# Packed table places and register handling in the super-tile accumulation, with reordered PE and DVE work at the start of the tail phase

A Trainium2 kernel in raw Bass, reviewed for correctness before it was run.

## The reference

~~~python
import numpy as np
import jax
import jax.numpy as jnp
def _softmax(x, axis=-1):
    return jax.nn.softmax(x, axis=axis)
def _gelu(x):
    return jax.nn.gelu(x, approximate=True)
def _silu(x):
    return jax.nn.silu(x)
def _sigmoid(x):
    return jax.nn.sigmoid(x)
def _layernorm(x, axis=-1, eps=1e-05):
    m = jnp.mean(x, axis=axis, keepdims=True)
    v = jnp.var(x, axis=axis, keepdims=True)
    return (x - m) / jnp.sqrt(v + eps)
def _scatter_add(tgt, idx, src, axis=0):
    return tgt.at[idx].add(src)
def _segment_sum(src, seg, n):
    return jax.ops.segment_sum(src, seg, n)
kernel_name = 'mk_gnn_resnorm_d1_gnn_r8_c74cbb'
def setup_inputs(seed: int=0):
    np.random.seed(seed)
    _w = jnp.asarray
    def _rec_inputs():
        import jax
        import jax.numpy as jnp
        _gk = jax.random.key(seed)
        x = -0.0003713 + 1 * jax.random.normal(jax.random.fold_in(_gk, 1), (6250, 256), jnp.float32)
        src = jax.random.randint(jax.random.fold_in(_gk, 2), (100000,), 0, 6250, jnp.int32)
        dst = jnp.minimum((6250 * jax.random.uniform(jax.random.fold_in(_gk, 3), (100000,)) ** 2.0).astype(jnp.int32), 49999)
        _o = jnp.argsort(dst, stable=True)
        src = src[_o]
        dst = dst[_o]
        edge_attr_64 = 0.000189758 + 1.00013 * jax.random.normal(jax.random.fold_in(_gk, 12), (100000, 64), jnp.float32)
        return (x, src, dst, edge_attr_64)
    x, src, dst, edge_attr_64 = _rec_inputs()
    def _L0_gnn_setup():
        import jax, jax.numpy as jnp
        import numpy as np
        N_NODES = 6250
        N_EDGES = 100000
        NODE_IN = 256
        EDGE_OUT = 64
        GLOBAL_IN = 128
        NODE_OUT = 256
        HIDDEN = 512
        N_GRAPHS = 64
        key = jax.random.key(seed)
        ks = jax.random.split(key, 8)
        x = jax.random.normal(ks[0], (N_NODES, NODE_IN), dtype=jnp.float32)
        edge_index = jax.random.randint(ks[1], (2, N_EDGES), 0, N_NODES, dtype=jnp.int64)
        edge_attr = jax.random.normal(ks[2], (N_EDGES, EDGE_OUT), dtype=jnp.float32)
        u = jax.random.normal(ks[3], (N_GRAPHS, GLOBAL_IN), dtype=jnp.float32)
        batch = jnp.sort(jax.random.randint(ks[4], (N_NODES,), 0, N_GRAPHS, dtype=jnp.int64))
        in_dim = NODE_IN + EDGE_OUT + GLOBAL_IN
        b1s = 1.0 / np.sqrt(in_dim)
        b2s = 1.0 / np.sqrt(HIDDEN)
        W1 = jax.random.uniform(ks[5], (in_dim, HIDDEN), dtype=jnp.float32, minval=-b1s, maxval=b1s)
        b1 = jnp.zeros((HIDDEN,), dtype=jnp.float32)
        W2 = jax.random.uniform(ks[6], (HIDDEN, NODE_OUT), dtype=jnp.float32, minval=-b2s, maxval=b2s)
        b2 = jnp.zeros((NODE_OUT,), dtype=jnp.float32)
        return {'x': x, 'edge_index': edge_index, 'edge_attr': edge_attr, 'u': u, 'batch': batch, 'W1': W1, 'b1': b1, 'W2': W2, 'b2': b2}
    _L0_gnn_all = _L0_gnn_setup()
    _L0_gnn_in = {k: v for k, v in _L0_gnn_all.items() if k in ('u', 'W1', 'b1', 'W2', 'b2')}
    del _L0_gnn_all
    return {'x': x, 'src': src, 'dst': dst, 'edge_attr_64': edge_attr_64, 'L0_gnn_u': _L0_gnn_in['u'], 'L0_gnn_W1': _L0_gnn_in['W1'], 'L0_gnn_b1': _L0_gnn_in['b1'], 'L0_gnn_W2': _L0_gnn_in['W2'], 'L0_gnn_b2': _L0_gnn_in['b2']}
def reference(x, src, dst, edge_attr_64, L0_gnn_u, L0_gnn_W1, L0_gnn_b1, L0_gnn_W2, L0_gnn_b2):
    import jax
    import jax.numpy as jnp
    def _L0_gnn_ref(x, edge_index, edge_attr, u, batch, W1, b1, W2, b2):
        import jax, jax.numpy as jnp
        import numpy as np
        N_NODES = 6250
        N_EDGES = 100000
        NODE_IN = 256
        EDGE_OUT = 64
        GLOBAL_IN = 128
        NODE_OUT = 256
        HIDDEN = 512
        N_GRAPHS = 64
        n = x.shape[0]
        src = edge_index[0]
        sums = jax.ops.segment_sum(edge_attr, src, num_segments=n)
        counts = jax.ops.segment_sum(jnp.ones((edge_attr.shape[0],), edge_attr.dtype), src, num_segments=n)
        edge_attr_agg = sums / jnp.maximum(counts, 1.0)[:, None]
        u_expanded = u[batch]
        combined = jnp.concatenate([x, edge_attr_agg, u_expanded], axis=1)
        h = jax.nn.relu(combined @ W1 + b1)
        return h @ W2 + b2
    edge_index = jnp.stack([src, dst])
    batch0 = jnp.zeros((6250,), jnp.int32)
    x = _layernorm(x + _L0_gnn_ref(x, edge_index, edge_attr_64, L0_gnn_u, batch0, L0_gnn_W1, L0_gnn_b1, L0_gnn_W2, L0_gnn_b2), axis=-1)
    return x
_drawn_inputs = setup_inputs
def setup_inputs(seed=0):
    import zlib
    import numpy as np
    out = dict(_drawn_inputs(seed))
    spreads = {'L0_gnn_b1': (0.0, 0.1), 'L0_gnn_b2': (0.0, 0.1)}
    factors = {}
    for name, (base, spread) in spreads.items():
        noise = np.random.default_rng([zlib.crc32(name.encode()), seed]).standard_normal(out[name].shape)
        drawn = base * np.exp(spread * noise) if base else spread * noise
        out[name] = jnp.asarray(drawn.astype(out[name].dtype))
    for name, factor in factors.items():
        out[name] = (out[name] * factor).astype(out[name].dtype)
    return out
~~~

## The kernel before

This version passed the check below.

Parts that the change does not touch are left out, as marked.

~~~python
from contextlib import ExitStack
import concourse.bass as bass
from concourse import mybir
F32 = mybir.dt.float32
F32R = mybir.dt.float32r
BF16 = mybir.dt.bfloat16
I16 = mybir.dt.int16
I32 = mybir.dt.int32
U32 = mybir.dt.uint32
U16 = mybir.dt.uint16
U8 = mybir.dt.uint8
ALU = mybir.AluOpType
ACT = mybir.ActivationFunctionType
AX = mybir.AxisListType
P = 128
NODES, DIM = 6250, 256
EDGES, FEAT = 100000, 64
HID = 512
EPS = 1e-5
NP = 125
COLS = NODES // NP
BUCKETS = COLS // 2
ROW = FEAT + 1
XPART = 112
KX = DIM // P
KH = HID // P
FULL = EDGES // P
PART_ROWS = EDGES - FULL * P
BT = 3
CB = 6
CT = BT * CB
PITCH = [FEAT + 2 * h for h in range(3)]
PLANE_AT = CT * PITCH[1]
EDGE_COLS = 2 * PLANE_AT + CT * PITCH[2]
CHUNKS = -(-(FULL + 1) // CT)
TILES = CHUNKS * CT
BATCHES = CHUNKS * CB
HALF_S = CB // 2
HALF_C = CHUNKS // 2
GROUP = 4
SLOTS = GROUP
assert (BT * P + BUCKETS * (GROUP - 1)) // GROUP <= P
MOST_GROUPS = (BT * P + BUCKETS * (GROUP - 1)) // GROUP
PLANE = FEAT + 2
PART = 3 * PLANE
NODE = PLANE + FEAT
GROW = SLOTS * PART
LAST_EDGES = [sum(P if t < FULL - (CHUNKS - 1) * CT else PART_ROWS if t == FULL - (CHUNKS - 1) * CT else 0
                  for t in range(s, CT, CB)) for s in range(CB)]
MOST_ROWS = (CHUNKS - 1) * CB * MOST_GROUPS + sum((n + BUCKETS * (GROUP - 1)) // GROUP for n in LAST_EDGES)
SUPERS = (MOST_ROWS + BUCKETS * (P - 1)) // P
SUPER_PAIRS = -(-SUPERS // 2)
ZERO_SUPER = 2 * SUPER_PAIRS
TRASH = (ZERO_SUPER + 2) * P
TRASH_SLOTS = CB
ZTRASH = TRASH + TRASH_SLOTS * P
CLEARS = BUCKETS + 1
SORT_ROWS = ZTRASH + CLEARS * P
SPARE = P - MOST_GROUPS
SUPER_COLS = -(-SUPERS // P)
PLACES = SLOTS * P
OWN = 1024
assert MOST_GROUPS * GROUP < OWN
E1 = BUCKETS + 1
SOON = 24
MAGIC = 12582912.0
CLEAR_BATCHES = BATCHES - SOON
CLEAR_LAST = CLEARS * P - (SPARE - 1) * CLEAR_BATCHES
assert 0 < CLEAR_LAST <= CLEAR_BATCHES
FAR = 1.0e6
FAR_ROW = 65000.0
BIN = BUCKETS * CT
TILE_BIN = BUCKETS * CB
BANK_COLS = 512 // ROW
PAIR_BANKS = -(-BUCKETS // BANK_COLS)
BANKS = 2 * PAIR_BANKS
PSUM_BUFS = 3
PAIR_BUFS = 8
HOT_BUFS = 4
BODY = 2 * PAIR_BUFS
SUP_TURNS = SUPER_PAIRS // PAIR_BUFS
PLACES_AT_ONCE = 4
assert 2 * SUPER_PAIRS - SUP_TURNS * BODY <= PLACES_AT_ONCE
ACT_SLOT = SLOTS - 1
ACT_OF = 4
ACT_TURN = BODY // ACT_OF * (ACT_OF - 1)
def act_slots(k):
    return k // ACT_OF * (ACT_OF - 1) + min(k % ACT_OF, ACT_OF - 1)
TURN = 3
TURNS = CHUNKS // TURN
assert CHUNKS == TURNS * TURN + 2
X_FIRST = 3
WHERE_CHUNK = 30
X_LAST = COLS - CHUNKS - X_FIRST
LOOK = 11
LOOKS = -(-(BATCHES - SOON) // LOOK)
assert LOOKS + 3 <= CHUNKS
X_COLS = 10
X_PIECES = COLS // X_COLS
X_PIECE = X_COLS * DIM
B2_AHEAD = 3
Z_BUFS = 3
assert X_PIECES * X_COLS == COLS and X_COLS % 2 == 0 and X_COLS // 2 >= B2_AHEAD
STEPS = COLS // 2
PAIR = 10
PAIRS = STEPS // PAIR
NW = 2 * NP
def build(nc, x, src, attr, u, w1, b1, w2, b2, out):
    sorted_rows = nc.dram_tensor("sorted_rows", [SORT_ROWS, GROW], BF16, kind="Internal").ap()
    first_d = nc.dram_tensor("first_d", [BATCHES, E1], U8, kind="Internal").ap()
    jump_d = nc.dram_tensor("jump_d", [BATCHES, E1], U16, kind="Internal").ap()
    clear_d = nc.dram_tensor("clear_d", [CLEARS * P], U32, kind="Internal").ap()
    where_d = nc.dram_tensor("where_d", [2, SUPER_COLS * P], I32, kind="Internal").ap()
    src_main = src[0:FULL * P].rearrange("(p t) -> p t", p=P)
    attr_main = attr[0:FULL * P, :].rearrange("(p t) f -> p (t f)", p=P)
    x_v = x.rearrange("(p c) d -> p (c d)", p=NP)
    out_v = out.rearrange("(p c) d -> p (c d)", p=NP)
    ctx = ExitStack()
    edge_ctx = ExitStack()
    with ctx:
        def sb(name, shape, dt=F32):
            return ctx.enter_context(nc.sbuf_tensor(name, shape, dt))
        def edge_sb(name, shape, dt=F32):
            return edge_ctx.enter_context(nc.sbuf_tensor(name, shape, dt))
        def pb(name, shape, dt=F32):
            return ctx.enter_context(nc.psum_tensor(name, shape, dt))
        def sem(name):
            return ctx.enter_context(nc.semaphore(name))
        where_row = sb("where_row", [1, 2 * SUPER_COLS * P], I32)
        ident = sb("ident", [P, P])
        b2_all = sb("b2_all", [P, DIM])
        eps_col = sb("eps_col", [P, 1])
        node_of = sb("node_of", [P, 2 * P], I16)
        pre = sb("pre", [P, COLS * HID // P * NP])
        stats = sb("stats", [P, 2, 2, 6])
        mv = sb("mv", [P, 2, 2, 2])
        std = sb("std", [P, 2, 2])
        rstd = sb("rstd", [P, 2, 2])
# ... lines 139 to 181 left out
        sscan = [edge_sb(f"sscan{a}", [P, E1]) for a in range(2)]
        jump = edge_sb("jump", [P, CB, E1], U16)
        zrow = edge_sb("zrow", [P, CLEARS])
        zlimit = edge_sb("zlimit", [P, BUCKETS])
        passed = edge_sb("passed", [P, SUPER_COLS, BUCKETS])
        bucket_at = edge_sb("bucket_at", [P, SUPER_COLS])
        bank_at = edge_sb("bank_at", [P, SUPER_COLS])
        column = edge_sb("column", [P, SUPER_COLS])
        beyond = edge_sb("beyond", [P, SUPER_COLS])
        where = edge_sb("where", [P, 2, SUPER_COLS], I32)
        chosen = edge_sb("chosen", [P, SOON * E1])
        edge_ctx.close()
        def plane(a, h):
            return attr_buf[a][:, h * PLANE_AT:h * PLANE_AT + CT * PITCH[h]].rearrange("p (t f) -> p t f", f=PITCH[h])
        def parts(a, t):
            halves = attr_buf[a][:, :].bitcast(BF16)
            return bass.AP(halves.tensor, 2 * t * FEAT + 1,
                           [list(halves.ap[0]), [2 * (PLANE_AT + 2 * t), 3], [2, PLANE]])
        H_AT = (COLS * KH * NP * 4 - CHUNKS * BIN * 2) // 4
        in_bucket = pre[:, H_AT:COLS * KH * NP].bitcast(BF16)
        def scratch(at, n):
            return perm_all[:, at * TILES:at * TILES + n]
        src_i = scratch(0, TILES).bitcast(I32)
# ... lines 205 to 210 left out
        EARLY = X_FIRST * KH * NP
        def early(at, n):
            return pre[:, EARLY + at:EARLY + at + n]
        w1u = early(0, HID)
# ... lines 215 to 220 left out
        made_at = EARLY + HID + X_FIRST * DIM
        def making(at, n):
            return pre[:, made_at + at:made_at + at + n]
        groups = making(0, TILE_BIN).rearrange("p (s b) -> p s b", s=CB)
# ... lines 225 to 235 left out
        sup_pair = [h_ctx.enter_context(nc.sbuf_tensor(f"sup{k}", [P, 2, SLOTS, PART], BF16)) for k in range(PAIR_BUFS)]
        sup = [sup_pair[k // 2][:, k % 2, :, :] for k in range(BODY)]
        onehot = [h_ctx.enter_context(nc.sbuf_tensor(f"onehot{k}", [P, SLOTS, 2 * P], BF16)) for k in range(HOT_BUFS)]
        apart = [h_ctx.enter_context(nc.sbuf_tensor(f"apart{k}", [P, 2 * P], BF16)) for k in range(2)]
# ... lines 240 to 245 left out
        ps = pb("ps", [P, 8 * 512])
        def bank(k, n=512, at=0):
            return ps[:, k * 512 + at:k * 512 + at + n]
        count_p = bank(0, BIN)
        before_p = bank(1, CB * BUCKETS).rearrange("p (s b) -> p s b", s=CB)
        total_p = bank(2, BUCKETS)
        slot_p = [[bank(2 * a + r // 2, PART, r % 2 * 256) for r in range(SLOTS)] for a in range(PSUM_BUFS)]
        slots_p = [ps[:, 2 * a * 512:2 * a * 512 + SLOTS * 256].rearrange("p (r w) -> p r w", w=256)[:, :, 0:PART]
                   for a in range(PSUM_BUFS)]
        xt_p = [bank(6, KX * NP), bank(0, KX * NP)]
        rank_p = bank(6, BIN)
        bias_p = bank(5, KH)
        pre_p = [bank(7, KH * NP), bank(1, KH * NP)]
        table_p = [bank(k, min(BANK_COLS, BUCKETS - k // 2 * BANK_COLS) * ROW) for k in range(BANKS)]
        h_p = [ps[:, 2 * b * 512:(2 * b + 2) * 512] for b in range(2)]
        y_p = [bank(4 + b) for b in range(2)]
        aggt_p = [bank(6 + b, NW) for b in range(2)]
        s_fill = sem("s_fill")
        s_const = sem("s_const")
        s_clear = sem("s_clear")
        s_src = sem("s_src")
        s_node = sem("s_node")
        s_bucket = sem("s_bucket")
        s_count = sem("s_count")
# ... lines 270 to 337 left out
        PSUM_FREE = PSUM_BUFS
        PERM_FREE = CB
        CONSTS = 18 + SLOTS
        SUP_FREE = BODY
        block = ctx.enter_context(nc.Block())
        @block.sync
        def _(sp):
# ... lines 345 to 402 left out
            for half in range(2):
                turn(3 + half)
                sp.dma_start(w1e_raw[half * FEAT:(half + 1) * FEAT, :], w1[DIM:DIM + FEAT, :]).then_inc(s_w2, 16)
            for k in range(KH):
                turn(5 + k)
                sp.dma_start(w2_raw[:, k * DIM:(k + 1) * DIM], w2[k * P:(k + 1) * P, :]).then_inc(s_w2, 16)
            with sp.Fori(5 + KH, TURNS) as m:
                turn(m)
            sp.wait_ge(s_where, 2)
            with nc.allow_non_contiguous_dma(reason="three values per partition"):
                sp.dma_start(where_d.rearrange("w (p k) -> p w k", k=SUPER_COLS), where[:, :, :]).then_inc(s_where_out, 16)
            sp.wait_ge(s_sorted, (CHUNKS - 1 - TURN) * CB + PERM_FREE)
            load_attr(0, CHUNKS - 2)
            sp.wait_ge(s_sorted, (CHUNKS - TURN) * CB + PERM_FREE)
            full = FULL - (CHUNKS - 1) * CT
            sp.dma_start(attr_buf[1][:, 0:full * FEAT], attr_main[:, (CHUNKS - 1) * CT * FEAT:FULL * FEAT]
                         ).then_inc(s_attr[1], 16)
            sp.dma_start(attr_buf[1][0:PART_ROWS, full * FEAT:(full + 1) * FEAT], attr[FULL * P:EDGES, :]
                         ).then_inc(s_attr[1], 16)
            sp.wait_ge(s_where_out, 16)
            sp.dma_start(where_row[:, :], where_d.rearrange("w i -> (w i)").unsqueeze(0)).then_inc(s_where_in, 16)
            for c in range(TURNS * TURN, CHUNKS + X_LAST):
                sp.wait_ge(s_xt_p, c - TURN + 1 + X_FIRST)
                load_x(c % TURN, c)
            sp.wait_ge(s_where_in, 16)
            row_regs = [sp.alloc_register(f"row_reg{k}") for k in range(PAIR_BUFS)]
            def find_rows(m, count=PAIR_BUFS):
                sp.load(row_regs[0:count], where_row[0:1, bass.ds(m * PAIR_BUFS + SUPER_COLS * P, count)])
            def super_turn(m, count=PAIR_BUFS, found=False):
                if not found:
                    find_rows(m, count)
                for k in range(count):
                    at = sp.snap(row_regs[k], min_val=0, max_val=ZERO_SUPER * P)
                    sp.wait_ge(s_added, m * BODY + (2 * k + 2))
                    sp.dma_start(sup_pair[k][:, :, :, :].rearrange("p s r w -> p s (r w)"),
                                 sorted_rows[bass.ds(at, 2 * P), :].rearrange("(s p) w -> p s w", p=P)
                                 ).then_inc(s_sup[k], 16)
# ... lines 440 to 462 left out
        def _(pool):
# ... lines 464 to 480 left out
            nc.gpsimd.memset(group_size[:, :], 0.0).then_inc(s_const, 1)
            nc.gpsimd.memset(zeros[:, :], 0.0).then_inc(s_const, 1)
            nc.gpsimd.memset(eps_col[:, :], EPS).then_inc(s_const, 1)
            nc.gpsimd.iota(lane_i[:, :], pattern=[[0, 1]], base=0, channel_multiplier=1).then_inc(s_const, 1)
# ... lines 485 to 487 left out
            nc.gpsimd.iota(ztrash_i[:, :], pattern=[[P, CLEARS]], base=ZTRASH, channel_multiplier=1).then_inc(s_const, 1)
            nc.gpsimd.iota(super_i[:, :], pattern=[[1, SUPER_COLS]], base=0, channel_multiplier=SUPER_COLS).then_inc(s_const, 1)
            for r in range(SLOTS):
                nc.gpsimd.iota(place_of[:, r * P:(r + 1) * P], pattern=[[GROUP, P]], base=r - OWN,
# ... lines 492 to 662 left out
        def _(pe):
# ... lines 664 to 690 left out
            def transpose_first(d):
                transpose_x(d, x_first[0:NP, d * DIM:(d + 1) * DIM])
            def count(c):
                return nc.tensor.matmul(count_p[0:CHUNKS, :], one_chunk[:, CHUNKS - 1 - c:2 * CHUNKS - 1 - c],
                                        in_bucket[:, c * BIN:(c + 1) * BIN], start=(c == 0), stop=(c == CHUNKS - 1))
# ... lines 696 to 702 left out
            for c in range(HALF_C, CHUNKS):
                last = count(c)
            last.then_inc(s_count, 1)
            first_layer_x(1)
            transpose_first(2)
# ... lines 708 to 712 left out
            for k in range(CB - 1):
                last = nc.tensor.matmul(
                    before_p[0:CHUNKS, k + 1:CB, :], ones[0:CHUNKS, 0:CHUNKS],
                    groups_b[0:CHUNKS, k, :].unsqueeze(1).to_broadcast([CHUNKS, CB - 1 - k, BUCKETS]),
                    start=False, stop=(k == CB - 2))
            last.then_inc(s_prefix, 1)
            def rank(c):
                hots = in_bucket[:, bass.ds(c * BIN, BIN)]
# ... lines 721 to 725 left out
                nc.tensor.matmul(rank_p.rearrange("p (t n) -> p t n", t=BT),
                                 group_size[:, bass.ds(c, 1)].to_broadcast([P, P]), begin,
                                 start=False, stop=True).then_inc(s_rank_p, 1)
            def sort_batch(c, a, s):
                pe.wait_ge(s_perm, c * CB + (s + 1))
# ... lines 731 to 733 left out
                for r in range(SLOTS):
                    for t in range(BT):
                        places = perm[s][:, t, r * P:(r + 1) * P]
                        last = nc.tensor.matmul(slot_p[s % PSUM_BUFS][r].rearrange("p (h f) -> p h f", f=PLANE), places,
                                                parts(a, t * CB + s), start=(t == 0 and r % 2 == 0),
                                                stop=(t == BT - 1 and r % 2 == 1))
                last.then_inc(s_sorted, 1)
            def chunk(c, m, a, ranks=True, first=False):
                pe.wait_ge(s_aux, c + 1)
                for s in range(CB - 2):
                    sort_batch(c, a, s)
                pe.wait_ge(s_pos, c + 2 if ranks else CHUNKS)
                if first:
                    pe.wait_ge(s_x[a], m * 32 + 32)
                    transpose_x(c + X_FIRST, x_stage[a][0:NP, :])
                first_layer_x(c + X_FIRST)
                following = (a + 1) % TURN
                pe.wait_ge(s_x[following], m * 32 + (32 if following else 64))
                transpose_x(c + (1 + X_FIRST), x_stage[following][0:NP, :])
                sort_batch(c, a, CB - 2)
# ... lines 754 to 783 left out
            for k in range(2, BANKS - 2):
                clear_table(k)
            first_layer_x(COLS - 1, (X_LAST - 1) % 2, others=1)
            clear_table(0)
            clear_table(BANKS - 2)
            pe.wait_ge(s_pre, COLS)
            clear_table(1 if X_LAST % 2 else BANKS - 1)
            pe.wait_ge(s_pre, COLS + 1)
            clear_table(BANKS - 1 if X_LAST % 2 else 1)
            pe.wait_ge(s_where_in, 16)
            table_regs = [pe.alloc_register(f"table_reg{k}") for k in range(BODY)]
            last_regs = [pe.alloc_register(f"last_reg{k}") for k in range(PLACES_AT_ONCE)]
            def find_tables(regs, at):
                pe.load(regs, where_row[0:1, bass.ds(at, PLACES_AT_ONCE)])
            def super_turn(m, regs, count=BODY):
                for k in range(count):
                    at = pe.snap(regs[k], donate=k >= PLACES_AT_ONCE, min_val=0, max_val=(PAIR_BANKS - 1) * 1024 + (BANK_COLS - 1) * ROW)
                    makers = 1 if k % ACT_OF == ACT_OF - 1 else 2
                    pe.wait_ge(s_hot[k % HOT_BUFS], makers)
                    pe.sem_inc(s_hot[k % HOT_BUFS], -makers)
                    for r in range(SLOTS):
                        for h in range(2):
                            for part, width in ((0, FEAT), (1, FEAT), (2, ROW)):
                                last = nc.tensor.matmul(ps[:, bass.ds(at + h * 512, width)],
                                                        onehot[k % HOT_BUFS][:, r, h * P:(h + 1) * P],
                                                        sup[k][:, r, part * PLANE:part * PLANE + width],
                                                        start=False, stop=False)
                        if r == 1 and k % PLACES_AT_ONCE == 2 and count == BODY:
                            following = k - 2 + PLACES_AT_ONCE
                            find_tables(regs[following % BODY:following % BODY + PLACES_AT_ONCE], m * BODY + following)
                    last.then_inc(s_added, 1)
            find_tables(table_regs[0:PLACES_AT_ONCE], 0)
            with pe.Fori(0, SUP_TURNS) as m:
                super_turn(m, table_regs)
            find_tables(last_regs, SUP_TURNS * BODY)
            super_turn(SUP_TURNS, last_regs, 2 * SUPER_PAIRS - SUP_TURNS * BODY)
            for k in range(BANKS):
                last = nc.tensor.matmul(table_p[k], zeros[:, :], zeros[:, 0:1].to_broadcast([P, table_p[k].shape[1]]),
                                        start=False, stop=True)
            last.then_inc(s_table, 1)
            pe.wait_ge(s_w_lo, 2)
            pe.wait_ge(s_agg, 4)
            pe.sem_inc(s_aggt_p, PAIR)
            pe.sem_inc(s_h_p, 2)
            pe.sem_inc(s_y, 2)
            def transpose_means(g, b):
                if g >= 2:
                    pe.wait_ge(s_aggt, g - 1)
                pe.wait_ge(s_mean_lo, g // 2 + 1)
                for c in range(2):
                    both = mean_parts[g // 2 % 2][0:NP, g % 2 * 2 + c, :, :].rearrange("p s f -> p (s f)")
                    last = nc.tensor.transpose(aggt_p[b][:, c * NP:(c + 1) * NP], both.bitcast(F32), ident[0:NP, 0:NP])
                last.then_inc(s_aggt_p, 1)
            def first_layer_edges(g, b):
                pe.wait_ge(s_aggt, g + 1)
                if g == 1:
                    pe.wait_ge(s_agg, 6)
                pe.wait_ge(s_hsum, g * 2 + 2)
                for k in range(KH):
                    at = k // 2 * 512 + k % 2 * NW
                    nc.tensor.matmul(h_p[b][:, at:at + NW], w1er[0][:, k * P:(k + 1) * P], aggt[b][:, :],
                                     start=True, stop=False)
                    last = nc.tensor.matmul(h_p[b][:, at:at + NW], w1er[1][:, k * P:(k + 1) * P], aggt[b][:, :],
                                            start=False, stop=True)
                last.then_inc(s_h_p, 1)
            def second_layer(g, b):
                if g == 0:
                    pe.wait_ge(s_agg, BANKS)
                pe.wait_ge(s_h, g + 1)
                pe.wait_ge(s_z, g * 2 + 2)
                for c in range(2):
                    for part in range(2):
                        if part == 1:
                            pe.wait_ge(s_h_lo, g * 2 + (c + 1 + 4))
                        for k in range(KH):
                            at = (c * KH + k) * NP
                            for w_part in range(2 - part):
                                last = nc.tensor.matmul(y_p[b][0:NP, c * DIM:(c + 1) * DIM],
                                                        h_r[b][part][:, at:at + NP],
                                                        w2r[w_part][:, k * DIM:(k + 1) * DIM],
                                                        start=(part == k == w_part == 0), stop=(part == 1 and k == KH - 1))
                last.then_inc(s_y, 1)
            transpose_means(0, 0)
            transpose_means(1, 1)
            first_layer_edges(0, 0)
            for g in range(STEPS):
                if g + 2 < STEPS:
                    transpose_means(g + 2, g % 2)
                if g + 1 < STEPS:
                    first_layer_edges(g + 1, 1 - g % 2)
                second_layer(g, g % 2)
        @block.vector
        def _(dve):
# ... lines 877 to 886 left out
            dve.wait_ge(s_node, 2)
            nc.vector.tensor_scalar(work, src_f, 1.0 / COLS, -0.5 + 0.5 / COLS, ALU.mult, ALU.add).then_inc(s_node, 1)
            dve.wait_ge(s_node, 3)
            nc.vector.tensor_scalar(node_p, work, MAGIC, MAGIC, ALU.add, ALU.subtract).then_inc(s_node, 1)
            dve.wait_ge(s_node, 4)
            nc.vector.scalar_tensor_tensor(node_c, node_p, -float(COLS), src_f, ALU.mult, ALU.add).then_inc(s_node, 1)
            dve.wait_ge(s_node, 5)
            nc.vector.tensor_scalar(work, node_c, 0.5, -0.25, ALU.mult, ALU.add).then_inc(s_node, 1)
            dve.wait_ge(s_node, 6)
            nc.vector.tensor_scalar(src_f, work, MAGIC, MAGIC, ALU.add, ALU.subtract).then_inc(s_node, 1)
# ... lines 897 to 901 left out
            for h in range(0, CHUNKS, HALF_C):
                for b in range(BUCKETS):
                    nc.vector.tensor_scalar(hots[:, h * BT:(h + HALF_C) * BT, b, :],
                                            bucket.rearrange("p (n s) -> p n s", s=CB)[:, h * BT:(h + HALF_C) * BT, :],
                                            float(b), None, ALU.is_equal).then_inc(s_bucket, 1)
            nc.vector.scalar_tensor_tensor(work, src_f, -2.0, node_c, ALU.mult, ALU.add).then_inc(s_node, 1)
            dve.wait_ge(s_node, 8)
            nc.vector.scalar_tensor_tensor(work, work, float(P), node_p, ALU.mult, ALU.add).then_inc(s_node, 1)
            dve.wait_ge(s_node, 9)
            nc.vector.tensor_scalar(node_at[:, :], work, 1.0, None, ALU.add).then_inc(s_node, 1)
            def half(a, part, h):
                return plane(a, part)[:, :, 0:FEAT].rearrange("p (t s) f -> p t s f", s=CB)[
                    :, :, h * HALF_S:(h + 1) * HALF_S, :]
# ... lines 915 to 924 left out
            def place(c):
                dve.wait_ge(s_rank_p, c + 1)
                nc.vector.tensor_reduce(pos[:, bass.ds(c * CT, CT)].rearrange("p (t s) -> p t s", s=CB), rank_p.rearrange("p (t b s) -> p t s b", b=BUCKETS, s=CB),
                                        AX.X, ALU.min).then_inc(s_pos, 1)
            for h in range(2):
                rest(h, 0, 16)
# ... lines 931 to 936 left out
            nc.vector.tensor_scalar(groups[0:CHUNKS, :, :], groups[0:CHUNKS, :, :], 1.0 / GROUP, 0.5 - 0.5 / GROUP,
                                    ALU.mult, ALU.add).then_inc(s_group, 1)
            dve.wait_ge(s_group, 2)
            nc.vector.tensor_scalar(groups[0:CHUNKS, :, :], groups[0:CHUNKS, :, :], MAGIC, MAGIC,
# ... lines 941 to 946 left out
            flat = [v[0:CHUNKS, :, :].rearrange("c s b -> c (s b)") for v in (running, scan[0], scan[1])]
            nc.vector.tensor_tensor_scan(flat[2], flat[0], flat[1], 0.0, ALU.mult, ALU.add).then_inc(s_group, 1)
            begin = scan[1]
            dve.wait_ge(s_group, 6)
# ... lines 951 to 953 left out
            dve.wait_ge(s_prefix, 1)
            nc.vector.tensor_scalar(supers[:, :], total_p, 1.0 / P, 0.5 - 0.5 / P, ALU.mult, ALU.add).then_inc(s_supers, 1)
            nc.vector.tensor_copy(total[:, :], total_p).then_inc(s_supers, 1)
            dve.wait_ge(s_supers, 9)
# ... lines 958 to 965 left out
            nc.vector.scalar_tensor_tensor(rows, super_of[0:CHUNKS, 0:BUCKETS].unsqueeze(1).to_broadcast([CHUNKS, CB, BUCKETS]),
                                           float(P), begin[0:CHUNKS, :, 0:BUCKETS], ALU.mult, ALU.subtract).then_inc(s_supers, 1)
            dve.wait_ge(s_supers, 12)
            nc.vector.tensor_tensor(rows, rows, before_p[0:CHUNKS, :, :], ALU.add).then_inc(s_supers, 1)
# ... lines 970 to 972 left out
            def constants():
                dve.wait_ge(s_const, CONSTS)
                nc.vector.tensor_copy(lane[:, 0:1], lane_i[:, :]).then_inc(s_pick, 1)
                nc.vector.tensor_scalar(lane[:, 1:2], lane_i[:, :], float(-P), None, ALU.add).then_inc(s_pick, 1)
                nc.vector.tensor_copy(trash[:, :], trash_i[:, :]).then_inc(s_pick, 1)
                nc.vector.tensor_copy(ztrash[:, :], ztrash_i[:, :]).then_inc(s_pick, 1)
                nc.vector.tensor_copy(super_f[:, :], super_i[:, :]).then_inc(s_pick, 1)
            def find_rows(k, lo, hi):
                dve.wait_ge(s_place_in[min(k, 1)], 2 * 16)
                dve.wait_ge(s_pick, 5 + 2 * k)
                n = (hi - lo) * E1
                nc.vector.scalar_tensor_tensor(chosen[:, 0:n], first[:, lo * E1:hi * E1], lane[:, 0:1],
                                               jumps[:, lo * E1:hi * E1], ALU.is_le, ALU.mult).then_inc(s_pick, 1)
                dve.wait_ge(s_pick, 6 + 2 * k)
                nc.vector.tensor_reduce(picked[:, lo:hi], chosen[:, 0:n].rearrange("p (j b) -> p j b", b=E1),
# ... lines 988 to 990 left out
                nc.vector.scalar_tensor_tensor(idx[0:rows, lo:hi], picked[0:rows, lo:hi], lane[0:rows, 0:1],
                                               trash[0:rows, lo:hi], ALU.add, ALU.min).then_inc(s_idx, 1)
            place(0)
            def find_places(c, s):
                dve.wait_ge(s_pos, c + 1)
                dve.wait_ge(s_sorted, c * CB + (s + 1))
                for t in range(BT):
                    last = nc.vector.tensor_scalar(perm[s][:, t, :], place_of[:, :],
                                                   pos[:, bass.ds(c * CT + (t * CB + s), 1)], None, ALU.is_equal)
                last.then_inc(s_perm, 1)
            def chunk(c, a, loaded, look=None):
                ahead = (a + 1) % TURN
# ... lines 1003 to 1025 left out
            nc.vector.tensor_scalar(zrow[:, 0:BUCKETS], super_of[:, 1:E1], float(P), lane[:, 1:2], ALU.mult, ALU.add
                                    ).then_inc(s_lookup, 1)
            nc.vector.tensor_scalar(zrow[:, BUCKETS:CLEARS], super_of[:, BUCKETS:E1], float(P), lane[:, 0:1],
                                    ALU.mult, ALU.add).then_inc(s_idx, 1)
            nc.vector.scalar_tensor_tensor(zlimit[:, :], super_of[:, 0:BUCKETS], float(P), total[:, :], ALU.mult, ALU.add
                                           ).then_inc(s_lookup, 1)
            dve.wait_ge(s_lookup, 2)
            nc.vector.tensor_tensor(zlimit[:, :], zrow[:, 0:BUCKETS], zlimit[:, :], ALU.is_lt).then_inc(s_lookup, 1)
            dve.wait_ge(s_lookup, 3)
            nc.vector.scalar_tensor_tensor(zrow[:, 0:BUCKETS], zlimit[:, :], FAR, zrow[:, 0:BUCKETS], ALU.mult, ALU.add
                                           ).then_inc(s_lookup, 1)
            dve.wait_ge(s_lookup, 4)
            dve.wait_ge(s_idx, 2)
            nc.vector.tensor_tensor(zidx[:, :], zrow[:, :], ztrash[:, :], ALU.min).then_inc(s_idx, 1)
            def look(c):
                return c, SOON + (c - 1) * LOOK, min(SOON + c * LOOK, BATCHES)
            def find_supers():
                nc.vector.tensor_tensor(passed[:, :, :],
                                        super_of[:, 1:E1].unsqueeze(1).to_broadcast([P, SUPER_COLS, BUCKETS]),
                                        super_f[:, :].unsqueeze(2).to_broadcast([P, SUPER_COLS, BUCKETS]), ALU.is_le
                                        ).then_inc(s_lookup, 1)
                nc.vector.tensor_scalar(beyond[:, :], super_f[:, :], 2.0, super_of[:, BUCKETS:E1], ALU.mult, ALU.is_ge
                                        ).then_inc(s_lookup, 1)
                dve.wait_ge(s_lookup, 6)
                nc.vector.tensor_reduce(bucket_at[:, :], passed[:, :, :], AX.X, ALU.add).then_inc(s_lookup, 1)
                nc.vector.scalar_tensor_tensor(beyond[:, :], beyond[:, :], FAR, super_f[:, :], ALU.mult, ALU.add
                                               ).then_inc(s_lookup, 1)
                dve.wait_ge(s_lookup, 8)
                nc.vector.tensor_scalar(where[:, 1, :], beyond[:, :], float(ZERO_SUPER // 2), float(2 * P), ALU.min,
                                        ALU.mult).then_inc(s_where, 1)
                nc.vector.tensor_scalar(column[:, :], bucket_at[:, :], float(BUCKETS - 1), None, ALU.min).then_inc(s_lookup, 1)
                dve.wait_ge(s_lookup, 9)
                nc.vector.tensor_scalar(bank_at[:, :], column[:, :], 1.0 / BANK_COLS, -0.5 + 0.5 / BANK_COLS, ALU.mult,
                                        ALU.add).then_inc(s_lookup, 1)
                dve.wait_ge(s_lookup, 10)
                nc.vector.tensor_scalar(bank_at[:, :], bank_at[:, :], MAGIC, MAGIC, ALU.add, ALU.subtract
                                        ).then_inc(s_lookup, 1)
                nc.vector.tensor_scalar(column[:, :], column[:, :], float(ROW), None, ALU.mult).then_inc(s_lookup, 1)
                dve.wait_ge(s_lookup, 12)
                nc.vector.scalar_tensor_tensor(where[:, 0, :], bank_at[:, :], float(1024 - BANK_COLS * ROW), column[:, :],
                                               ALU.mult, ALU.add).then_inc(s_where, 1)
            for c in range(1, CHUNKS - 2):
                if c == WHERE_CHUNK:
                    find_supers()
                chunk(c, c % TURN, ((c + 1) // TURN + 1) * 16, look(c) if c <= LOOKS else None)
            chunk(CHUNKS - 2, (CHUNKS - 2) % TURN, 16 * (TURNS + 2))
            chunk(CHUNKS - 1, (CHUNKS - 1) % TURN, None)
            def super_turn(m, count=BODY):
                for k in range(count):
                    if k % 2 == 0:
                        dve.wait_ge(s_sup[k // 2], m * 16 + 16)
                    dve.wait_ge(s_added, m * BODY + (k + 1 + SUP_FREE - HOT_BUFS))
                    for r in range(SLOTS if k % ACT_OF == ACT_OF - 1 else ACT_SLOT):
                        last = nc.vector.tensor_scalar(onehot[k % HOT_BUFS][:, r, :], node_of[:, :], place_in[k][:, r, :],
                                                       None, ALU.is_equal)
                    last.then_inc(s_hot[k % HOT_BUFS], 1)
            with dve.Fori(0, SUP_TURNS) as m:
                super_turn(m)
# ... lines 1084 to 1094 left out
            for k in range(BANKS):
                lo, hi, sums = table_bank(k)
                nc.vector.tensor_scalar(counts[:, k % 2, lo:hi].unsqueeze(2), sums[:, :, FEAT:ROW], 1.0, None, ALU.max
                                        ).then_inc(s_rc, 1)
            dve.wait_ge(s_rc, BANKS)
            nc.vector.reciprocal(rcount[:, :], rcount[:, :]).then_inc(s_rc, 1)
            dve.wait_ge(s_rc, BANKS + 1)
            dve.wait_ge(s_w_lo, 2)
            mean_of = means[:, :].rearrange("p (b h f) -> p h b f", h=2, f=FEAT)
            def mean(k):
                lo, hi, sums = table_bank(k)
                nc.vector.tensor_tensor(mean_of[:, k % 2, lo:hi, :], sums[:, :, 0:FEAT],
                                        counts[:, k % 2, lo:hi].unsqueeze(2).to_broadcast([P, hi - lo, FEAT]),
                                        ALU.mult).then_inc(s_agg, 1)
            def hidden_sum(g, b):
                dve.wait_ge(s_h_p, g + 3)
                both = pre[:, bass.ds(g * (2 * KH * NP), 2 * KH * NP)].rearrange("p (c k n) -> p k c n", c=2, n=NP)
                for r in range(2):
                    nc.vector.tensor_tensor(
                        both[:, 2 * r:2 * r + 2, :, :],
                        h_p[b][:, r * 512:r * 512 + 2 * NW].rearrange("p (k c n) -> p k c n", k=2, c=2),
                        both[:, 2 * r:2 * r + 2, :, :], ALU.add).then_inc(s_hsum, 1)
            def split_means(q):
                b, n = q % 2, min(4, COLS - q * 4)
                if q >= 2:
# ... lines 1120 to 1141 left out
            def finish_norm(g, b):
# ... lines 1143 to 1145 left out
                nc.vector.scalar_tensor_tensor(shift[0:NP, b, :], mv[0:NP, b, :, 0], -1.0, rstd[0:NP, b, :],
                                               ALU.mult, ALU.mult).then_inc(s_shift, 1)
            def step(g):
                if g % 2 == 0 and 2 * (g // 2 + 2) < STEPS:
                    split_means(g // 2 + 2)
                moments(g, g % 2)
                if g + 2 < STEPS:
                    hidden_sum(g + 2, g % 2)
                finish_norm(g, g % 2)
            for k in (6, 7, 0, 1):
                mean(k)
            dve.wait_ge(s_agg, 4)
            for q in range(2):
                split_means(q)
            for k in (2, 3, 4, 5):
                mean(k)
            hidden_sum(0, 0)
            hidden_sum(1, 1)
            for g in range(STEPS):
                step(g)
_INS = ["x", "src", "edge_attr_64", "L0_gnn_u", "L0_gnn_W1", "L0_gnn_b1", "L0_gnn_W2", "L0_gnn_b2"]
def kernel(**inputs):
    import numpy as _np
    import concourse.bacc as _bacc
    from concourse import mybir as _mybir
    from concourse.bass_utils import run_bass_kernel_spmd as _run
    nc = _bacc.Bacc("TRN2", target_bir_lowering=False, num_devices=1)
    arrays, args = {}, []
    for name in _INS:
        a = _np.ascontiguousarray(inputs[name])
        arrays[f"in_{name}"] = a
        args.append(nc.dram_tensor(f"in_{name}", a.shape, _mybir.dt.from_np(a.dtype), kind="ExternalInput").ap())
    out = nc.dram_tensor("out_0", (NODES, DIM), F32, kind="ExternalOutput").ap()
# ... lines 1179 to 1182 left out
~~~

## The change

The table places of two consecutive super tiles are packed into one 32-bit word, so that one PE register load of four words serves eight supers; the PE loop is unrolled to two turns so that four register sets can rotate. At the end of the accumulation, one-column matmuls close each PSUM bank, and filler matmuls into unused columns of bank 7 keep the PE busy while the first means are taken. The second layer runs both columns' high parts before their low parts, and DVE interleaves the remaining means with the first splits and hidden sums.

~~~diff
--- before.py
+++ after.py
@@ -56,9 +56,11 @@
 ZTRASH = TRASH + TRASH_SLOTS * P
 CLEARS = BUCKETS + 1
 SORT_ROWS = ZTRASH + CLEARS * P
 SPARE = P - MOST_GROUPS
-SUPER_COLS = -(-SUPERS // P)
+SUPER_COLS = 2 * -(-SUPERS // (2 * P))
+PLACE_COLS = SUPER_COLS // 2
+PLACE_BASE = 4096
 PLACES = SLOTS * P
 OWN = 1024
 assert MOST_GROUPS * GROUP < OWN
 E1 = BUCKETS + 1
@@ -77,10 +79,15 @@
 PSUM_BUFS = 3
 PAIR_BUFS = 8
 HOT_BUFS = 4
 BODY = 2 * PAIR_BUFS
+UNUSED = 512 - (BUCKETS - (PAIR_BANKS - 1) * BANK_COLS) * ROW
+FILLERS = 17
 SUP_TURNS = SUPER_PAIRS // PAIR_BUFS
-PLACES_AT_ONCE = 4
+WORDS_AT_ONCE = 4
+PLACES_AT_ONCE = 2 * WORDS_AT_ONCE
+TURNS_AT_ONCE = 2
+assert SUP_TURNS % TURNS_AT_ONCE == 0
 assert 2 * SUPER_PAIRS - SUP_TURNS * BODY <= PLACES_AT_ONCE
 ACT_SLOT = SLOTS - 1
 ACT_OF = 4
 ACT_TURN = BODY // ACT_OF * (ACT_OF - 1)
@@ -109,9 +116,10 @@
     sorted_rows = nc.dram_tensor("sorted_rows", [SORT_ROWS, GROW], BF16, kind="Internal").ap()
     first_d = nc.dram_tensor("first_d", [BATCHES, E1], U8, kind="Internal").ap()
     jump_d = nc.dram_tensor("jump_d", [BATCHES, E1], U16, kind="Internal").ap()
     clear_d = nc.dram_tensor("clear_d", [CLEARS * P], U32, kind="Internal").ap()
-    where_d = nc.dram_tensor("where_d", [2, SUPER_COLS * P], I32, kind="Internal").ap()
+    places_d = nc.dram_tensor("places_d", [PLACE_COLS * P], I32, kind="Internal").ap()
+    rows_d = nc.dram_tensor("rows_d", [SUPER_COLS * P], I32, kind="Internal").ap()
     src_main = src[0:FULL * P].rearrange("(p t) -> p t", p=P)
     attr_main = attr[0:FULL * P, :].rearrange("(p t) f -> p (t f)", p=P)
     x_v = x.rearrange("(p c) d -> p (c d)", p=NP)
     out_v = out.rearrange("(p c) d -> p (c d)", p=NP)
@@ -125,9 +133,9 @@
         def pb(name, shape, dt=F32):
             return ctx.enter_context(nc.psum_tensor(name, shape, dt))
         def sem(name):
             return ctx.enter_context(nc.semaphore(name))
-        where_row = sb("where_row", [1, 2 * SUPER_COLS * P], I32)
+        where_row = sb("where_row", [1, (PLACE_COLS + SUPER_COLS) * P], I32)
         ident = sb("ident", [P, P])
         b2_all = sb("b2_all", [P, DIM])
         eps_col = sb("eps_col", [P, 1])
         node_of = sb("node_of", [P, 2 * P], I16)
@@ -187,9 +195,10 @@
         bucket_at = edge_sb("bucket_at", [P, SUPER_COLS])
         bank_at = edge_sb("bank_at", [P, SUPER_COLS])
         column = edge_sb("column", [P, SUPER_COLS])
         beyond = edge_sb("beyond", [P, SUPER_COLS])
-        where = edge_sb("where", [P, 2, SUPER_COLS], I32)
+        where_places = edge_sb("where_places", [P, PLACE_COLS], I32)
+        where_rows = edge_sb("where_rows", [P, SUPER_COLS], I32)
         chosen = edge_sb("chosen", [P, SOON * E1])
         edge_ctx.close()
         def plane(a, h):
             return attr_buf[a][:, h * PLANE_AT:h * PLANE_AT + CT * PITCH[h]].rearrange("p (t f) -> p t f", f=PITCH[h])
@@ -256,8 +265,9 @@
         rank_p = bank(6, BIN)
         bias_p = bank(5, KH)
         pre_p = [bank(7, KH * NP), bank(1, KH * NP)]
         table_p = [bank(k, min(BANK_COLS, BUCKETS - k // 2 * BANK_COLS) * ROW) for k in range(BANKS)]
+        unused_p = bank(BANKS - 1, UNUSED, 512 - UNUSED)
         h_p = [ps[:, 2 * b * 512:(2 * b + 2) * 512] for b in range(2)]
         y_p = [bank(4 + b) for b in range(2)]
         aggt_p = [bank(6 + b, NW) for b in range(2)]
         s_fill = sem("s_fill")
@@ -408,27 +418,29 @@
                 sp.dma_start(w2_raw[:, k * DIM:(k + 1) * DIM], w2[k * P:(k + 1) * P, :]).then_inc(s_w2, 16)
             with sp.Fori(5 + KH, TURNS) as m:
                 turn(m)
             sp.wait_ge(s_where, 2)
-            with nc.allow_non_contiguous_dma(reason="three values per partition"):
-                sp.dma_start(where_d.rearrange("w (p k) -> p w k", k=SUPER_COLS), where[:, :, :]).then_inc(s_where_out, 16)
+            with nc.allow_non_contiguous_dma(reason="a few values per partition"):
+                sp.dma_start(places_d.rearrange("(p k) -> p k", k=PLACE_COLS), where_places[:, :]).then_inc(s_where_out, 16)
+                sp.dma_start(rows_d.rearrange("(p k) -> p k", k=SUPER_COLS), where_rows[:, :]).then_inc(s_where_out, 16)
             sp.wait_ge(s_sorted, (CHUNKS - 1 - TURN) * CB + PERM_FREE)
             load_attr(0, CHUNKS - 2)
             sp.wait_ge(s_sorted, (CHUNKS - TURN) * CB + PERM_FREE)
             full = FULL - (CHUNKS - 1) * CT
             sp.dma_start(attr_buf[1][:, 0:full * FEAT], attr_main[:, (CHUNKS - 1) * CT * FEAT:FULL * FEAT]
                          ).then_inc(s_attr[1], 16)
             sp.dma_start(attr_buf[1][0:PART_ROWS, full * FEAT:(full + 1) * FEAT], attr[FULL * P:EDGES, :]
                          ).then_inc(s_attr[1], 16)
-            sp.wait_ge(s_where_out, 16)
-            sp.dma_start(where_row[:, :], where_d.rearrange("w i -> (w i)").unsqueeze(0)).then_inc(s_where_in, 16)
+            sp.wait_ge(s_where_out, 2 * 16)
+            sp.dma_start(where_row[:, 0:PLACE_COLS * P], places_d.unsqueeze(0)).then_inc(s_where_in, 16)
+            sp.dma_start(where_row[:, PLACE_COLS * P:], rows_d.unsqueeze(0)).then_inc(s_where_in, 16)
             for c in range(TURNS * TURN, CHUNKS + X_LAST):
                 sp.wait_ge(s_xt_p, c - TURN + 1 + X_FIRST)
                 load_x(c % TURN, c)
-            sp.wait_ge(s_where_in, 16)
+            sp.wait_ge(s_where_in, 2 * 16)
             row_regs = [sp.alloc_register(f"row_reg{k}") for k in range(PAIR_BUFS)]
             def find_rows(m, count=PAIR_BUFS):
-                sp.load(row_regs[0:count], where_row[0:1, bass.ds(m * PAIR_BUFS + SUPER_COLS * P, count)])
+                sp.load(row_regs[0:count], where_row[0:1, bass.ds(m * PAIR_BUFS + PLACE_COLS * P, count)])
             def super_turn(m, count=PAIR_BUFS, found=False):
                 if not found:
                     find_rows(m, count)
                 for k in range(count):
@@ -789,16 +801,22 @@
             pe.wait_ge(s_pre, COLS)
             clear_table(1 if X_LAST % 2 else BANKS - 1)
             pe.wait_ge(s_pre, COLS + 1)
             clear_table(BANKS - 1 if X_LAST % 2 else 1)
-            pe.wait_ge(s_where_in, 16)
-            table_regs = [pe.alloc_register(f"table_reg{k}") for k in range(BODY)]
-            last_regs = [pe.alloc_register(f"last_reg{k}") for k in range(PLACES_AT_ONCE)]
-            def find_tables(regs, at):
-                pe.load(regs, where_row[0:1, bass.ds(at, PLACES_AT_ONCE)])
-            def super_turn(m, regs, count=BODY):
+            pe.wait_ge(s_where_in, 2 * 16)
+            SETS = TURNS_AT_ONCE * BODY // PLACES_AT_ONCE
+            place_regs = [[pe.alloc_register(f"place_reg{a}_{k}") for k in range(WORDS_AT_ONCE)] for a in range(SETS + 1)]
+            most = (PAIR_BANKS - 1) * 1024 + (BANK_COLS - 1) * ROW
+            assert most < PLACE_BASE and (most + 1) * PLACE_BASE < 1 << 24
+            def find_places(a, word):
+                pe.load(place_regs[a], where_row[0:1, bass.ds(word, WORDS_AT_ONCE)])
+            def super_turn(m, first_set, count=BODY):
                 for k in range(count):
-                    at = pe.snap(regs[k], donate=k >= PLACES_AT_ONCE, min_val=0, max_val=(PAIR_BANKS - 1) * 1024 + (BANK_COLS - 1) * ROW)
+                    a = first_set + k // PLACES_AT_ONCE
+                    if k % 2 == 0:
+                        word = pe.snap(place_regs[a][k % PLACES_AT_ONCE // 2], donate=a > 0, min_val=0, max_val=most * PLACE_BASE + most)
+                    at = nc.s_assert_within(word >> 12 if k % 2 else word & PLACE_BASE - 1, min_val=0, max_val=most,
+                                            skip_runtime_bounds_check_because="both halves of a word are made as places of a table's column")
                     makers = 1 if k % ACT_OF == ACT_OF - 1 else 2
                     pe.wait_ge(s_hot[k % HOT_BUFS], makers)
                     pe.sem_inc(s_hot[k % HOT_BUFS], -makers)
                     for r in range(SLOTS):
@@ -807,21 +825,23 @@
                                 last = nc.tensor.matmul(ps[:, bass.ds(at + h * 512, width)],
                                                         onehot[k % HOT_BUFS][:, r, h * P:(h + 1) * P],
                                                         sup[k][:, r, part * PLANE:part * PLANE + width],
                                                         start=False, stop=False)
-                        if r == 1 and k % PLACES_AT_ONCE == 2 and count == BODY:
-                            following = k - 2 + PLACES_AT_ONCE
-                            find_tables(regs[following % BODY:following % BODY + PLACES_AT_ONCE], m * BODY + following)
+                        if r == 1 and k % PLACES_AT_ONCE == PLACES_AT_ONCE // 2 and count == BODY:
+                            find_places((a + 1) % SETS, m * (BODY // 2) + (k // PLACES_AT_ONCE + 1) * WORDS_AT_ONCE)
                     last.then_inc(s_added, 1)
-            find_tables(table_regs[0:PLACES_AT_ONCE], 0)
-            with pe.Fori(0, SUP_TURNS) as m:
-                super_turn(m, table_regs)
-            find_tables(last_regs, SUP_TURNS * BODY)
-            super_turn(SUP_TURNS, last_regs, 2 * SUPER_PAIRS - SUP_TURNS * BODY)
+            find_places(0, 0)
+            with pe.Fori(0, SUP_TURNS // TURNS_AT_ONCE) as m:
+                for n in range(TURNS_AT_ONCE):
+                    super_turn(m * TURNS_AT_ONCE + n, n * (BODY // PLACES_AT_ONCE))
+            find_places(SETS, SUP_TURNS * BODY // 2)
+            super_turn(SUP_TURNS, SETS, count=2 * SUPER_PAIRS - SUP_TURNS * BODY)
             for k in range(BANKS):
-                last = nc.tensor.matmul(table_p[k], zeros[:, :], zeros[:, 0:1].to_broadcast([P, table_p[k].shape[1]]),
-                                        start=False, stop=True)
+                last = nc.tensor.matmul(table_p[k][:, 0:1], zeros[:, :], zeros[:, 0:1], start=False, stop=True)
             last.then_inc(s_table, 1)
+            pe.wait_ge(s_agg, 2)
+            for k in range(FILLERS):
+                nc.tensor.matmul(unused_p, zeros[:, :], zeros[:, 0:1].to_broadcast([P, UNUSED]), start=True, stop=True)
             pe.wait_ge(s_w_lo, 2)
             pe.wait_ge(s_agg, 4)
             pe.sem_inc(s_aggt_p, PAIR)
             pe.sem_inc(s_h_p, 2)
@@ -850,19 +870,20 @@
                 if g == 0:
                     pe.wait_ge(s_agg, BANKS)
                 pe.wait_ge(s_h, g + 1)
                 pe.wait_ge(s_z, g * 2 + 2)
-                for c in range(2):
-                    for part in range(2):
+                for part in range(2):
+                    for c in range(2):
                         if part == 1:
                             pe.wait_ge(s_h_lo, g * 2 + (c + 1 + 4))
                         for k in range(KH):
                             at = (c * KH + k) * NP
                             for w_part in range(2 - part):
                                 last = nc.tensor.matmul(y_p[b][0:NP, c * DIM:(c + 1) * DIM],
                                                         h_r[b][part][:, at:at + NP],
                                                         w2r[w_part][:, k * DIM:(k + 1) * DIM],
-                                                        start=(part == k == w_part == 0), stop=(part == 1 and k == KH - 1))
+                                                        start=(c == part == k == w_part == 0),
+                                                        stop=(c == part == 1 and k == KH - 1))
                 last.then_inc(s_y, 1)
             transpose_means(0, 0)
             transpose_means(1, 1)
             first_layer_edges(0, 0)
@@ -1050,9 +1071,9 @@
                 nc.vector.tensor_reduce(bucket_at[:, :], passed[:, :, :], AX.X, ALU.add).then_inc(s_lookup, 1)
                 nc.vector.scalar_tensor_tensor(beyond[:, :], beyond[:, :], FAR, super_f[:, :], ALU.mult, ALU.add
                                                ).then_inc(s_lookup, 1)
                 dve.wait_ge(s_lookup, 8)
-                nc.vector.tensor_scalar(where[:, 1, :], beyond[:, :], float(ZERO_SUPER // 2), float(2 * P), ALU.min,
+                nc.vector.tensor_scalar(where_rows[:, :], beyond[:, :], float(ZERO_SUPER // 2), float(2 * P), ALU.min,
                                         ALU.mult).then_inc(s_where, 1)
                 nc.vector.tensor_scalar(column[:, :], bucket_at[:, :], float(BUCKETS - 1), None, ALU.min).then_inc(s_lookup, 1)
                 dve.wait_ge(s_lookup, 9)
                 nc.vector.tensor_scalar(bank_at[:, :], column[:, :], 1.0 / BANK_COLS, -0.5 + 0.5 / BANK_COLS, ALU.mult,
@@ -1061,9 +1082,13 @@
                 nc.vector.tensor_scalar(bank_at[:, :], bank_at[:, :], MAGIC, MAGIC, ALU.add, ALU.subtract
                                         ).then_inc(s_lookup, 1)
                 nc.vector.tensor_scalar(column[:, :], column[:, :], float(ROW), None, ALU.mult).then_inc(s_lookup, 1)
                 dve.wait_ge(s_lookup, 12)
-                nc.vector.scalar_tensor_tensor(where[:, 0, :], bank_at[:, :], float(1024 - BANK_COLS * ROW), column[:, :],
+                nc.vector.scalar_tensor_tensor(bank_at[:, :], bank_at[:, :], float(1024 - BANK_COLS * ROW), column[:, :],
+                                               ALU.mult, ALU.add).then_inc(s_lookup, 1)
+                dve.wait_ge(s_lookup, 13)
+                both = bank_at[:, :].rearrange("p (k w) -> p k w", w=2)
+                nc.vector.scalar_tensor_tensor(where_places[:, :].unsqueeze(2), both[:, :, 1:2], float(PLACE_BASE), both[:, :, 0:1],
                                                ALU.mult, ALU.add).then_inc(s_where, 1)
             for c in range(1, CHUNKS - 2):
                 if c == WHERE_CHUNK:
                     find_supers()
@@ -1154,13 +1179,15 @@
                 finish_norm(g, g % 2)
             for k in (6, 7, 0, 1):
                 mean(k)
             dve.wait_ge(s_agg, 4)
-            for q in range(2):
-                split_means(q)
-            for k in (2, 3, 4, 5):
+            split_means(0)
+            for k in (2, 3):
                 mean(k)
+            split_means(1)
             hidden_sum(0, 0)
+            for k in (4, 5):
+                mean(k)
             hidden_sum(1, 1)
             for g in range(STEPS):
                 step(g)
 _INS = ["x", "src", "edge_attr_64", "L0_gnn_u", "L0_gnn_W1", "L0_gnn_b1", "L0_gnn_W2", "L0_gnn_b2"]
~~~

## The check

The check is the build for the chip, then a run in the instruction-level simulator with its race detector on. The run must end, and the outputs must be finite and agree with the reference within bounds. The ways it can end:

A. it passes
B. a data race: two accesses to the same memory (SBUF, PSUM or DRAM) that nothing orders, a PSUM bank conflict among them
C. a semaphore race: a wait that different increments can meet, or an increment or clear that is not ordered with a wait and can change what the wait sees
D. deadlock or hang: instructions wait on each other for ever, whether the build finds the cycle, the simulator stops, or the run times out
E. NaN or inf turns up in an output or on the way
F. wrong values: finite, but they differ from the reference by more than the check allows
G. a read of memory that was never written or still holds another tile's data, or an access out of bounds
H. the build refuses the kernel: no space, an operand or instruction that the hardware rules do not allow, or a check of the builder such as low-precision accumulation
I. the chip stops the program with an error

## The review, before the run

**Sizes.** SUPERS = 257, SUPER_PAIRS = 129, SUP_TURNS = 16. SUPER_COLS rises from 3 to 4 and PLACE_COLS = 2, so `where_row` stays at 768 words. SETS = 4, and the remainder is 2 supers.

**Packing.** `bank_at[p, j]` belongs to super 4p+j, and word 2p+k holds supers 4p+2k (low) and 4p+2k+1 (high). `places_d.rearrange("(p k) -> p k", k=PLACE_COLS)` therefore puts supers 2w and 2w+1 in word w. `most` = 3·1024 + 6·65 = 3462. The largest word is below 3463·4096 = 14,184,448 < 2^24, so the fp32 arithmetic is exact. `word & PLACE_BASE - 1` parses as `& 4095`. The matmul slice ends at 3462+512+65 = 4039 ≤ 4096.

**DVE chain.** `s_lookup` counts 4 before `find_supers`, 12 at the old wait, and 13 after the new in-place `bank_at`. `dve.wait_ge(s_lookup, 13)` is therefore exact. `s_where` still reaches 2 only after both outputs are written.

**DMA hops.** Two stores raise `s_where_out` to 32 and two loads raise `s_where_in` to 32. The shown SP and PE waits are all `2 * 16`. `find_rows` now starts at PLACE_COLS·P = 256, where the row values begin.

**Register sets.** Turn m' uses words 8m'..8m'+7.
- At k=4 the next set gets 8m'+4, and at k=12 it gets 8m'+8. Set (a+1)%4 is never the set in use.
- Set 0 is loaded before the loop and again in its body, and it is copied (`donate=a > 0` is false).
- Sets 1–3 are loaded once in the body before their only snap. Set 4 is loaded at word 128, which holds supers 256 and 257.
- The last prefetch reads words 128–131 of 256, in bounds.

**Closing matmuls.** Only column 0 of each bank now carries `stop=True`. `sort_batch` already closes a bank through one slot's columns (`stop=(t == BT - 1 and r % 2 == 1)`), and the whole bank is evacuated. Closing a bank through part of its columns is thus an accepted idiom here. Adding zero changes no value.

**Fillers.** `unused_p` is columns 260–511 of bank 7, and `table_p[7]` is 0–259. `start=True` clears written-bits, not data (the Trainium skill, "PSUM — Partial Sum Buffer"). `pe.wait_ge(s_agg, 2)` follows mean(6) and mean(7), so DVE has left bank 7 and is on banks 0 and 1. `aggt_p[1]` in bank 7 is written later by the same engine.

**Second layer.** Both columns share bank `y_p[b]`. The single `start` at c=part=k=w_part=0 clears the bits. Column 1's first matmul finds them clear and overwrites, then part 1 accumulates. A second `start` would have wiped column 0's bits, and the new condition avoids it. `s_h_lo` is still waited per column before that column's low part.

**DVE reorder.** `s_agg` reaches 6 after banks 2 and 3, and 8 after banks 4 and 5. PE's waits protect h_p[0] (banks 0, 1) at 4, h_p[1] (banks 2, 3) at 6, and y_p (banks 4, 5) at 8.
- `hidden_sum(0,0)` needs only `first_layer_edges(0,0)`, which needs no mean past the fourth.
- `hidden_sum(1,1)` sits behind `transpose_means(2,0)`, which needs `split_means(1)`, issued earlier. No cycle appears.
- `split_means(0)` and `split_means(1)` read columns 0–7, that is buckets 0–3 from banks 0 and 1, already covered by `dve.wait_ge(s_agg, 4)`.

**Least trust.** The fillers read `zeros` after `s_table`, which was formerly its last use. If its hidden allocation shared bytes with a tail buffer whose writes nothing orders against the fillers, that would be a race. It is filled at the start and used through the super phase, which argues for a permanent tensor.

Second, column 1's high part now relies on `s_h >= g + 1` alone. One count per step suggests that it covers both columns.

The edge buffers also grow by roughly a hundred bytes per partition, and the build must accept shift and mask on a snapped value.

Chances: A 85%, B 4%, C 1%, D 2%, E 1%, F 2%, G 1%, H 3%, I 1%.
Forecast: A

## The result

The version passed the check. It also gave the right result on a Trainium2 chip.

## Why

**Packed words.** The DVE writes `both[:, :, 1:2]`, the odd super's place, times 4096 plus the even super's place. The PE reads it back with `word >> 12 if k % 2 else word & PLACE_BASE - 1`, so odd `k` takes the high half.
- A place never exceeds 3462, so a word stays below 3463·4096 = 14,184,448, under 2^24. The DVE computes in fp32, so this bound keeps the value exact. The assert `(most + 1) * PLACE_BASE < 1 << 24` checks it in the code.
- With halves swapped, each super's rows would be added to its neighbour's table column wherever the two buckets differ.
- `SUPER_COLS` had to become even for the view `"p (k w) -> p k w"`. The old value 3 does not split into pairs.

**The added read-after-write.** `bank_at` is now rewritten in place, then read at once. `dve.wait_ge(s_lookup, 13)` stands between them. The count is 4 before `find_supers` and 12 at the old wait, so the new instruction makes it exactly 13.

**Two DMAs on one semaphore.** Both stores raise `s_where_out`, and both loads raise `s_where_in`. Every shown waiter asks for `2 * 16`, the full total, so both have landed. The Trainium skill, "DMA: Bandwidth & Descriptors", says that a wait for less can be met by a mix of increments from the two transfers. A wait left at 16 would have been that slip.

**Register sets.** There are 32/8 = 4 rotating sets.
- In each 16-super turn, `k` = 4 loads the next set with words 8m+4 to 8m+7, and `k` = 12 loads the set after it with words 8m+8 to 8m+11.
- The second turn of a trip starts at set 2 and ends by loading set 0 for the next trip.
- A load therefore never targets the set in use. The remainder set reads from word 128, which holds supers 256 and 257.

**Bank 7.** The fillers write columns 260 to 511 of a bank whose table takes columns 0 to 259. Disjoint columns do not prevent a PSUM bank conflict. `pe.wait_ge(s_agg, 2)` does, against the DVE: the means run in the order 6, 7, 0, 1, so the DVE has finished with bank 7. The `start=True` then clears bits that no later sum into the table needs.

**Shared `y_p` bank.** The new loop order opens both columns' sums together in one bank. Only `c == part == k == w_part == 0` starts. Column 1 finds its bits clear and overwrites, then both columns accumulate. With the old condition, column 1's start would have cleared column 0's bits. Column 0's low part would then have overwritten its high part.

**Moved means.** On the DVE, `mean(4)` and `mean(5)` now come after `hidden_sum(0, 0)`, which waits for `first_layer_edges(0, 0)`. On the PE that call comes before `second_layer(0, 0)`, the place that waits for `s_agg` to reach `BANKS`. The shown waits up to the end of that call ask for the first `s_mean_lo` count and for no `s_agg` above 4. The lines that raise `s_mean_lo`, `s_aggt` and the first `s_hsum` counts are left out, but the pass shows that they arrive, so the move closes no cycle. Fewer than six means before `hidden_sum(1, 1)` would have closed one, because `first_layer_edges(1, 1)` waits for `s_agg` 6. The count does not say which means: with banks 4 and 5 taken in place of 2 and 3, the wait would pass while banks 2 and 3, which that call overwrites, were still to be read.

**Not settled.** The ScalarE code and the allocation of `zeros` are not printed. That `s_h` covers both columns, and that `zeros` stays intact in the tail, follow only from the pass. No variant with a part removed was run.

## On a chip

The simulator pass leaves open whether the single `start` over two open sums, and the one-column closing matmuls, act the same on the physical written-bits. The Trainium skill, "PSUM — Partial Sum Buffer", supports both: a first matmul clears the bits of the whole bank in the quadrants it writes, and the closing flag has no observed effect. The right result on the chip agrees, while what the fillers gain in time rests on nothing shown.

## The review in hindsight

The forecast was right. The deciding steps were the counted ones: `dve.wait_ge(s_lookup, 13)` matched increment by increment, the four register sets followed through both turns, the `2 * 16` waits, and the single `start` in the second layer, with the reason why a second one would have been wrong.

Two steps were thinner than they read. "No cycle appears" was right, but it was written without placing `second_layer(0, 0)` and its wait for `BANKS` against the means of banks 4 and 5, which the change moved behind `hidden_sum(0, 0)`. That is the wait most affected by the move, and the PE order at the end of its block closes it.

The packing paragraph also fixed which super sits in which half, but did not tie the high half to odd `k` at `word >> 12 if k % 2`. Both gaps close in the printed code.

The two places named for least trust, `zeros` and `s_h`, rest on lines left out, and naming them as open was fair.

## What to carry to other kernels

When a loop order change leaves two sums open in one PSUM bank, recheck which matmul carries `start`: for sums over the same partitions and disjoint columns it should be only the first one issued in that bank, because a later one clears the other sum's bits. When one DMA becomes two on the same semaphore, raise every waiter to the full total. When work moves behind a wait on another engine, list each count that the other engine needs before it can satisfy that wait. When values are packed into one word through fp32 arithmetic, bound the word below 2^24 and match the writer's halves to the reader's.
